# A change to a kernel

A Trainium2 kernel in raw Bass. Each change is traced through the code before it is run; then its result is given, and at the end why.

## The inputs

From the reference program:

~~~python
kernel_name = 'mk_gnn_ffn_d2_gnn_r16_b7a4e7'
~~~

The reference program's inputs, by name, type and shape:

~~~text
x: float32 [6250, 256]
src: int32 [100000]
dst: int32 [100000]
edge_attr_64: float32 [100000, 64]
L0_gnn_W_fc: float32 [256, 256]
L0_gnn_W_e: float32 [64, 256]
L0_gnn_attn_h: float32 [8, 32]
L0_gnn_attn_e: float32 [8, 32]
L0_gnn_attn_t: float32 [8, 32]
L0_gnn_bias: float32 [8, 32]
L0_ffn_sW1: float32 [256, 256]
L0_ffn_sb1: float32 [256]
L0_ffn_sW2: float32 [256, 128]
L0_ffn_sb2: float32 [128]
L0_ffn_sW3: float32 [128, 256]
L0_ffn_sb3: float32 [256]
L0_ffn_eW1: float32 [4, 256, 128]
L0_ffn_eb1: float32 [4, 128]
L0_ffn_eW2: float32 [4, 128, 64]
L0_ffn_eb2: float32 [4, 64]
L0_ffn_eW3: float32 [4, 64, 256]
L0_ffn_eb3: float32 [4, 256]
L0_ffn_gW: float32 [256, 4]
L0_ffn_gb: float32 [4]
L1_gnn_W_src: float32 [256, 256]
L1_gnn_gamma: float32 [256]
L1_gnn_beta: float32 [256]
L1_ffn_router_w: float32 [32, 256]
L1_ffn_router_b: float32 [32]
L1_ffn_W1: float32 [32, 256, 64]
L1_ffn_b1: float32 [32, 64]
L1_ffn_W2: float32 [32, 64, 256]
L1_ffn_b2: float32 [32, 256]
~~~

## The kernel

This version passes the check below. Parts that the changes do not touch are left out, as marked.

~~~python
from contextlib import ExitStack, contextmanager
import concourse.bass as bass
from concourse import mybir
fp32 = mybir.dt.float32
bf16 = mybir.dt.bfloat16
i32 = mybir.dt.int32
u32 = mybir.dt.uint32
ALU = mybir.AluOpType
ACT = mybir.ActivationFunctionType
AX = mybir.AxisListType
P = 125
N, E, D = 6250, 100000, 256
NT = N // P
ES = E // P
KD = D // 128
H0, HD = 8, 32
DE = 64
NG, SH1, SH2, EH1, EH2 = 4, 256, 128, 128, 64
NE, EH = 32, 64
HB = NE * EH // 128
# ... lines 21 to 26 stand in the diff
SKIP = 4000000
GT = 2
GC = GT * P
ds = bass.ds
def hold(eng, sem, value, pace):
    eng.wait_ge(sem, value)
    eng.sem_inc(pace, 1)
# ... lines 34 to 41 left out
def alternate(eng, n, first, rest):
    first(0, 0)
    with eng.Fori(0, (n - 1) // 2) as i:
        rest(i * 2, 0, True)
        rest(i * 2 + 1, 1, True)
    rest(n - 1, 0, False)
def program(nc, x, src, dst, edge_attr, W_fc, W_e, attn_h, attn_e, attn_t, bias, sW1, sb1, sW2, sb2, sW3, sb3,
            eW1, eb1, eW2, eb2, eW3, eb3, gW, gb, W_src, gamma, beta, router_w, router_b, W1, b1, W2, b2, out):
    ctx = ExitStack()
    def dram(name, shape, dt=fp32):
        return nc.dram_tensor(name, shape, dt, kind="Internal").ap()
    FT = dram("ft_rows", (N, D + H0))
    ETD = dram("et_rows", (N, H0))
    STARTD = dram("et_at_starts", (E, H0))
    PRED = dram("score_parts", (E, H0))
    CONTD = dram("edge_goes_on", (E,))
# ... lines 58 to 63 stand in the diff
        def ps(stack, name, shape, dt=fp32):
            return stack.enter_context(nc.psum_tensor(name, shape, dt))
        current = []
        def sem(name):
            current[-1][1].append(current[-1][0].enter_context(nc.semaphore(name)))
            return current[-1][1][-1]
        def gather_sem(name):
            return ctx.enter_context(nc.semaphore(name))
# ... lines 72 to 78 left out
                    def _(sp):
                        for one in current[-1][1]:
                            sp.sem_clear(one)
                current.pop()
        def sems(name, n):
            return [sem(f"{name}{k}") for k in range(n)]
        sem.gather = lambda name, n=1: [gather_sem(f"{name}{k}") for k in range(n)]
        pace = {e: ctx.enter_context(nc.semaphore(f"pace_{e}")) for e in ("pe", "act", "dve", "pool", "sp")}
        MEAN = sb(ctx, "MEAN", [P, NT])
        RSTD = sb(ctx, "RSTD", [P, NT])
        ST = sb(ctx, "ST", [P, NT * 6])
        ident = sb(ctx, "ident", [128, 128])
        iota = sb(ctx, "iota", [128, 128])
        below = sb(ctx, "below", [128, 128])
        ones = sb(ctx, "ones", [1, 128])
        epsc = sb(ctx, "epsc", [128, 1])
        DEG = sb(ctx, "DEG", [P, NT])
        RDEG = sb(ctx, "RDEG", [P, NT])
        FIRSTI = sb(ctx, "FIRSTI", [P, NT], i32)
        RANKI = sb(ctx, "RANKI", [P, NT], i32)
# ... lines 99 to 103 left out
        with phase(), ExitStack() as s:
            X = sb(s, "X0", [P, NT * D])
            constants(nc, sem, ident, iota, below, ones, epsc)
            embed_nodes(nc, sb, ps, sem, sems, pace, x, W_fc, attn_h, attn_t, X, ST, MEAN, RSTD, ident, epsc, FT, ETD)
        with phase():
            prepare_edges(nc, sb, ps, sem, sems, pace, src, dst, edge_attr, W_e, attn_e, ident, iota, below,
                          ETD, STARTD, PRED, CONTD, RANKD, DEG, RDEG, FIRSTI, RANKI, SRCT, RELT, BASEI)
        with phase(), ExitStack() as s:
            ACC = sb(s, "ACC0", [128, KD * NR])
            attend(nc, sb, ps, sem, sems, pace, FT, PRED, CONTD, ident, iota, SRCT, RELT, BASEI, ACC)
            rank_rows(nc, sb, ps, sem, sems, pace, "a", ident, None, ACC, RSUMD)
        X = sb(ctx, "X", [P, NT * D])
        with phase():
            add_attention(nc, sb, sem, sems, pace, x, RSUMD, RANKI, bias, X, ST)
            norm_stats(nc, sb, sem, "b", X, ST, MEAN, RSTD, epsc)
            gated_experts(nc, sb, ps, sem, sems, pace, sW1, sb1, sW2, sb2, sW3, sb3, eW1, eb1, eW2, eb2, eW3, eb3,
                          gW, gb, X, ST, MEAN, RSTD, ident, ones)
# ... lines 121 to 138 stand in the diff
        @block.gpsimd
        def _(pool):
            nc.gpsimd.memset(ident[:, :], 0.0).then_inc(set0, 1)
            nc.gpsimd.memset(below[:, :], 1.0).then_inc(set0, 1)
            nc.gpsimd.memset(ones[:, :], 1.0)
            nc.gpsimd.memset(epsc[:, :], EPS)
            nc.gpsimd.iota(iota[:, :], pattern=[[1, 128]], base=0, channel_multiplier=0,
                           allow_small_or_imprecise_dtypes=True)
            pool.wait_ge(set0, 2)
            nc.gpsimd.affine_select(out=ident[:, :], in_=ident[:, :], compare_op=ALU.not_equal, fill=1.0,
                                    base=0, pattern=[[-1, 128]], channel_multiplier=1)
            nc.gpsimd.affine_select(out=below[:, :], in_=below[:, :], compare_op=ALU.is_gt, fill=0.0,
                                    base=0, pattern=[[1, 128]], channel_multiplier=-1)
def norm_stats(nc, sb, sem, tag, X, ST, MEAN, RSTD, epsc, rows=False):
# ... lines 153 to 171 left out
            def _(act):
                act.wait_ge(stats_done, 1)
                nc.scalar.activation(SD[:, :], MV[:, :, 1], ACT.Sqrt, bias=epsc[0:P, :]).then_inc(sd_done, 1)
# ... lines 175 to 177 left out
    x_in, w_in = sem("x_in"), sem("w_in")
# ... lines 179 to 206 left out
        NGR = NT // GT
        xn = [sb(s, f"xn{k}", [P, GT, D]) for k in range(2)]
        xnT = [sb(s, f"xnT{k}", [128, GT * KD * P]) for k in range(2)]
        row = [sb(s, f"row{k}", [P, GT, WX]) for k in range(2)]
        pT = [ps(s, f"pT{k}", [128, 512]) for k in range(2)]
        pF = [[ps(s, f"pF{k}_{m}", [128, 512]) for m in range(GT)] for k in range(2)]
        xn_ready, xn_free, t_ready, xT_ready = sem("xn_ready"), sem("xn_free"), sem("xn_T"), sem("xT_ready")
# ... lines 214 to 219 left out
                def norm(g, k, more=True):
                    hold(dve, xn_free, g + 1, pace["dve"])
                    for m in range(GT):
                        i = g * GT + m
                        nc.vector.tensor_scalar(xn[k][:, m, :], X[:, ds(i * D, D)], MEAN[:, ds(i, 1)],
                                                RSTD[:, ds(i, 1)], ALU.subtract, ALU.mult).then_inc(xn_ready, 1)
# ... lines 226 to 229 left out
                def turn(g, k):
                    hold(pe, xn_ready, g * GT + GT, pace["pe"])
                    for n in range(GT * KD):
                        last = nc.tensor.transpose(pT[k][:, n * P:(n + 1) * P],
                                                   xn[k][:, n // KD, n % KD * 128:(n % KD + 1) * 128], ident[0:P, 0:P])
                    last.then_inc(t_ready, 1)
# ... lines 236 to 299 left out
            pH = ps(t, "pH", [128, 512])
# ... lines 301 to 345 left out
                def _(pe):
                    pe.wait_ge(prep, 2)
                    for b in range(ES // QB):
                        if b:
                            pe.wait_ge(qc, b)
                        nc.tensor.transpose(pQ[0:P, 0:QB], QF[:, b, :], ident[0:QB, 0:QB]).then_inc(qt, 1)
# ... lines 352 to 358 left out
                def _(sp):
                    with sp.Fori(0, NCH // 2) as g:
                        for k in range(2):
                            hold(sp, e_free[k], g + 1, pace["sp"])
                            j = (g * 2 + k) * (C * DE)
                            sp.dma_start(ebuf[k][:, :], ev[:, ds(j, C * DE)]).then_inc(e_in[k], 16)
# ... lines 365 to 443 left out
                def _(pe):
                    pe.wait_ge(tot, 1)
                    for n in range(2):
                        last = nc.tensor.matmul(pQ[0:P, n:n + 1], below[0:P, 0:P], TOT[:, n:n + 1], start=True, stop=True)
                    last.then_inc(pre, 1)
# ... lines 449 to 532 left out
def attend(nc, sb, ps, sem, sems, pace, FT, PRED, CONTD, ident, iota, SRCT, RELT, BASEI, ACC):
    NCH = ES // UT
    SL = 3
    HT = UT // 2
    RW = D + H0
    with ExitStack() as s:
# ... lines 539 to 544 left out
        SC = sb(s, "SCT", [P, H0, UT])
# ... lines 546 to 572 left out
        pL = ps(s, "apL", [128, 512])
# ... lines 574 to 579 left out
            def _(sp):
                cv = CONTD.rearrange("(c m j) -> m c j", m=UT, j=P)
                for h in range(H0):
                    sp.dma_start(CONTU[h * UT:(h + 1) * UT, 0:NCH * P].rearrange("m (c j) -> m c j", j=P), cv).then_inc(ld, 16)
                sp.wait_ge(ld, 16 * H0)
# ... lines 585 to 627 left out
        e_ready, u_ready, v_ready, x_ready = sem("scores_T"), sem("scores_U"), sem("scores_less_max"), sem("scores_exp")
# ... lines 629 to 657 left out
                def load(c, k, i, more=True):
                    hold(sp, pre_free, c + 1, pace["sp"])
                    sp.dma_start(PRE[k][:, :, :], pv[:, ds(c * UT, UT), :]).then_inc(pre_in[k], 16)
# ... lines 661 to 680 left out
                def first(c, k, i):
                    act.sem_inc(fc_ready[1], 1)
                    for step in (penalties, exponentials, chain, attention):
                        step(c)
                    penalties(c + 1)
                def finish(h, n):
                    hold(act, val_ready[h], n, pace["act"])
                    for j in range(HT):
                        r = act.snap(regs[h][j], min_val=0, max_val=N - 1)
                        nc.scalar.activation(acc[:, :, ds(r, 1)], VAL[h][:, :, j:j + 1], ACT.Copy)
# ... lines 691 to 744 left out
                def first(c, k, i):
                    for step in (scores, ends, own_shares, attention, shares_before):
                        step(c)
# ... lines 748 to 797 left out
                    nc.vector.tensor_tensor_scan(U["first"][:, :], CT[:, 0:P], CT[:, 0:P], 1.0, ALU.mult, ALU.min)
# ... lines 799 to 837 left out
                    nc.vector.tensor_tensor(R["sb"][:, :], ends_of(GQ), XA[:, 1, :], ALU.mult)
# ... lines 839 to 854 left out
                    nc.vector.tensor_tensor(U["rest"][:, :], U["a"][:, :], U["own"][:, :], ALU.subtract)
# ... lines 856 to 993 left out
        pT = [ps(s, f"pRT{tag}{k}", [128, 512]) for k in range(K)]
        W = sb(s, f"RWT{tag}", [128, KD, D])
        w_in = sem(f"rank_w_in_{tag}")
        c_ready, t_ready, r_ready, r_out = (sems(f"col_ready_{tag}", K), sems(f"rank_T_{tag}", K),
                                            sems(f"rrow_ready_{tag}", K), sems(f"rrow_out_{tag}", K))
# ... lines 999 to 1048 left out
    b_in = sem("bias_in")
# ... lines 1050 to 1056 left out
            def _(sp):
                xv = x.rearrange("(p i) d -> p (i d)", i=NT)
                sp.dma_start(X[0:112, :], xv[0:112, :], max_dma_last_dim=4096).then_inc(b_in, 16)
                sp.dma_start(X[112:P, :], xv[112:P, :], max_dma_last_dim=4096).then_inc(b_in, 16)
                sp.dma_start(BI[:, :], bias.rearrange("h d -> (h d)").partition_broadcast(P)).then_inc(b_in, 16)
                sp.wait_ge(b_in, 48)
# ... lines 1063 to 1118 left out
def gated_experts(nc, sb, ps, sem, sems, pace, sW1, sb1, sW2, sb2, sW3, sb3, eW1, eb1, eW2, eb2, eW3, eb3, gW, gb,
                  X, ST, MEAN, RSTD, ident, ones):
    NB = NG * EH2 // 128
    with ExitStack() as s:
        w_in, w_set, w_pad = sem("ffn_w_in"), sem("ffn_w_set"), sem("ffn_w_pad")
# ... lines 1124 to 1138 left out
        xn = [sb(s, f"fxn{k}", [P, D]) for k in range(GT)]
        xT = [sb(s, f"fxT{k}", [128, KD, GC]) for k in range(2)]
# ... lines 1141 to 1148 left out
        pT = ps(s, "fpT", [128, 512])
# ... lines 1150 to 1152 left out
        pO = [ps(s, f"fpO{k}", [128, 512]) for k in range(GT)]
        xn_ready, t_ready, x_ready = sem("fxn_ready"), sem("fxT_psum"), sem("fxT_ready")
        l_ready, w_ready, wt_ready, wt_copied, wb_ready, ex_ready, gx_ready = (
            sem("glogits"), sem("gweights"), sem("gwT"), sem("gwT_copied"), sem("gw_spread"), sem("gexp"), sem("gexp_in"))
        e2_ready, e2w_ready, o_ready, x_done = sem("e2_ready"), sem("e2w_ready"), sems("fout", GT), sem("x_updated")
        o_read, l_read = sems("fout_read", GT), sem("glogits_read")
# ... lines 1159 to 1199 left out
        NGR = NT // GT
        with nc.Block() as block:
# ... lines 1202 to 1217 left out
                def normed(g):
                    for m in range(GT):
                        i = g * GT + m
                        nc.vector.tensor_scalar(xn[m][:, :], X[:, ds(i * D, D)], MEAN[:, ds(i, 1)],
                                                RSTD[:, ds(i, 1)], ALU.subtract, ALU.mult).then_inc(xn_ready, 1)
# ... lines 1223 to 1255 left out
                def first(g, k):
                    normed(g)
                    gates(g)
# ... lines 1259 to 1278 left out
                def normed(g, k):
                    hold(act, t_ready, g + 1, pace["act"])
                    nc.scalar.activation(xT[k][:, :, :].rearrange("p c (k q) -> p k c q", q=P),
                                         pT[:, 0:GT * KD * P].rearrange("p (k c q) -> p k c q", c=KD, q=P),
                                         ACT.Copy).then_inc(x_ready, 1)
# ... lines 1284 to 1289 left out
                def first(g, k):
                    normed(g, k)
                    exp_gates(g)
# ... lines 1293 to 1313 left out
            def _(pe):
# ... lines 1315 to 1341 left out
                def first(g, k):
                    turn(g)
                    logits(g, k)
                def rest(g, k, more):
# ... lines 1346 to 1370 left out
                    for m in range(GT):
# ... lines 1372 to 1376 left out
                        nc.tensor.matmul(o, ones[:, 0:P], SB3[:, :], start=False, stop=False)
                    hold(pe, e2w_ready, g + 1, pace["pe"])
                    for m in range(GT):
                        a = slice(m * P, (m + 1) * P)
                        for b in range(NB):
# ... lines 1382 to 1388 stand in the diff
        GA = sb(s, "GA", [128, KD])
        BE = sb(s, "BE", [128, KD])
        Z = sb(s, "Z", [128, KD, N])
        BST = sb(s, "BST", [128, KD, NT, 6])
        BMV = sb(s, "BMV", [128, KD, 2])
        SC = sb(s, "SC", [128, KD])
        SH = sb(s, "SH", [128, KD])
        Y = [sb(s, f"mY{k}", [P, K * D]) for k in range(2)]
        idx = [sb(s, f"midx{k}", [P, K], i32) for k in range(2)]
        xn = [sb(s, f"mxn{k}", [P, D]) for k in range(K)]
        z = [sb(s, f"mz{k}", [P, D]) for k in range(K)]
        zr = [sb(s, f"zr{k}", [128, KD, P]) for k in range(K)]
        pT = [ps(s, f"mpT{k}", [128, 512]) for k in range(K)]
        w_in, y_in, y_free, idx_ready = sem("bn_w_in"), sem.gather("my_in", 2), sems("my_free", 2), sems("midx_ready", 2)
        x_ready, z_ready, t_ready, b_read = (sems("mxn_ready", K), sems("mz_ready", K), sems("mz_T", K),
                                             sems("mz_copied", K))
        with nc.Block() as block:
            @block.sync
            def _(sp):
                sp.dma_start(GA[:, :], gamma.rearrange("(k p) -> p k", p=128), allow_slow_non_contiguous=True).then_inc(w_in, 16)
                sp.dma_start(BE[:, :], beta.rearrange("(k p) -> p k", p=128), allow_slow_non_contiguous=True).then_inc(w_in, 16)
                n = 32
                for k in range(KD):
                    for q in range(4):
                        a = slice(q * NE // 4, (q + 1) * NE // 4)
# ... lines 1414 to 1422 stand in the diff
                    for k in range(2):
                        hold(pool, y_free[k], g + 1, pace["pool"])
                        nc.gpsimd.memset(Y[k][:, :], 0.0).then_inc(idx_ready[k], 1)
                        nc.gpsimd.tensor_copy(idx[k][:, :], RANKI[:, ds((g * 2 + k) * K, K)]).then_inc(idx_ready[k], 1)
                        hold(pool, idx_ready[k], g * 2 + 2, pace["pool"])
                        for m in range(K):
                            pool.indirect_dma_start(Y[k][:, m * D:(m + 1) * D], None, RSUMD[:, :],
                                                    bass.IndirectOffsetOnAxis(ap=idx[k][:, m:m + 1], axis=0),
                                                    bounds_check=N - 1, oob_is_err=False).then_inc(y_in[k], 16)
            @block.vector
            def _(dve):
                for k in range(2):
                    dve.sem_inc(y_free[k], 1)
                with dve.Fori(0, NT // (2 * K)) as g:
                    for k in range(2):
                        c5 = g * 2 + k
                        for m in range(K):
                            nc.vector.tensor_scalar(xn[m][:, :], X[:, ds((c5 * K + m) * D, D)], MEAN[:, ds(c5 * K + m, 1)],
                                                    RSTD[:, ds(c5 * K + m, 1)], ALU.subtract, ALU.mult).then_inc(x_ready[m], 1)
# ... lines 1442 to 1454 left out
            def _(act):
                with act.Fori(0, NT // K) as g:
                    for m in range(K):
                        hold(act, t_ready[m], g + 1, pace["act"])
                        nc.scalar.activation(Z[:, :, ds((g * K + m) * P, P)],
                                             pT[m][:, 0:2 * P].rearrange("p (c q) -> p c q", c=KD), ACT.Copy).then_inc(b_read[m], 1)
# ... lines 1461 to 1489 left out
            def _(act):
                act.wait_ge(agg, 1)
                nc.scalar.activation(SC[:, :], SH[:, :], ACT.Sqrt, bias=epsc[:, :]).then_inc(sq, 1)
        zr_ready, zt_ready, zx_done = sems("zr_ready", K), sems("zT_psum", K), sems("z_added", K)
        with nc.Block() as block:
# ... lines 1495 to 1506 left out
            def _(pe):
                for m in range(K):
                    pe.sem_inc(zx_done[m], 1)
# ... lines 1510 to 1517 left out
            def _(dve):
                with dve.Fori(0, NT // K) as g:
                    for m in range(K):
                        hold(dve, zt_ready[m], g + 2, pace["dve"])
                        v = X[:, ds((g * K + m) * D, D)]
                        nc.vector.tensor_tensor(v, v, pT[m][0:P, 0:D], ALU.add).then_inc(zx_done[m], 1)
# ... lines 1524 to 1703 stand in the diff
        "L1_gnn_gamma", "L1_gnn_beta", "L1_ffn_router_w", "L1_ffn_router_b", "L1_ffn_W1", "L1_ffn_b1", "L1_ffn_W2",
        "L1_ffn_b2"]
def kernel(**inputs):
# ... lines 1707 to 1720 left out
~~~

## The check

Each version is built for the chip and then run in the instruction-level simulator with its race detector on. The run must end, and the outputs must be finite and agree with the reference within bounds. A version can fail by a data race, a semaphore race, a deadlock, NaN or inf, wrong values, a read of memory that it has not written, or a refusal by the build. The simulator fills memory that was never written with NaN and refuses most reads of bytes that still belong to an earlier tile.

## Change 1, to the kernel above

~~~diff
--- before.py
+++ after.py
@@ -21,6 +21,8 @@
 NR = N + P
 QB = 100
 UT = 16
+TL = (N + NE * 127) // 128
+PW = D + 3
 EPS = 1e-5
 SLOPE = 0.2
 LOW = -1.0e30
@@ -58,6 +60,7 @@
     RANKD = dram("edge_rank", (E,))
     RSUMD = dram("sums_by_rank", (N, D))
     XND = dram("normed_rows", (N, D))
+    SORTD = dram("rows_by_expert", (TL * 128, PW))
     with ctx:
         def sb(stack, name, shape, dt=fp32):
             return stack.enter_context(nc.sbuf_tensor(name, shape, dt))
@@ -121,18 +124,24 @@
         with phase(), ExitStack() as s:
             norm_stats(nc, sb, sem, "c", X, ST, MEAN, RSTD, epsc)
             store_normed(nc, sb, sem, sems, pace, X, MEAN, RSTD, XND)
+            PADT = sb(s, "PADT", [128, PW])
+            clear_sorted(nc, sb, sem, PADT, SORTD)
             ACC = sb(s, "ACC1", [128, KD * NR])
             sum_segments(nc, sb, ps, sem, sems, pace, "b", XND, iota, SRCT, RELT, BASEI, ACC)
             rank_rows(nc, sb, ps, sem, sems, pace, "b", ident, W_src, ACC, RSUMD)
         M1 = sb(ctx, "M1", [128, KD, NE * EH])
-        M2 = sb(ctx, "M2", [128, HB, D])
+        M2 = sb(ctx, "M2", [EH + 1, NE, D])
         with phase():
-            mean_layer(nc, sb, ps, sem, sems, pace, RSUMD, RANKI, RDEG, gamma, beta, W1, W2, M1, M2, X, ST, MEAN, RSTD,
+            mean_layer(nc, sb, ps, sem, sems, pace, RSUMD, RANKI, RDEG, gamma, beta, W1, W2, b2, M1, M2, X, ST, MEAN, RSTD,
                        ident, epsc)
+        PAY = sb(ctx, "PAY", [P, NT, PW])
+        POSI = sb(ctx, "POSI", [P, NT], i32)
+        TE1 = sb(ctx, "TE1", [1, TL], i32)
+        TE2 = sb(ctx, "TE2", [1, TL], i32)
         with phase():
             norm_stats(nc, sb, sem, "d", X, ST, MEAN, RSTD, epsc)
-            top_experts(nc, sb, ps, sem, sems, pace, router_w, router_b, M1, b1, M2, b2, X, MEAN, RSTD,
-                        ident, iota, ones, out)
+            route_tokens(nc, sb, ps, sem, sems, router_w, router_b, X, MEAN, RSTD, ident, iota, below, ones, PAY, POSI, TE1, TE2)
+            expert_tiles(nc, sb, ps, sem, sems, SORTD, PAY, POSI, TE1, TE2, M1, b1, M2, ident, out)
 def constants(nc, sem, ident, iota, below, ones, epsc):
     set0 = sem("const_set")
     with nc.Block() as block:
@@ -1382,7 +1391,7 @@
                             last = nc.tensor.matmul(pO[m][0:P, 0:D], e2w[:, b, a], E3[:, b, :], start=False, stop=(b == NB - 1))
                         last.then_inc(o_ready[m], 1)
                 alternate(pe, NGR, first, rest)
-def mean_layer(nc, sb, ps, sem, sems, pace, RSUMD, RANKI, RDEG, gamma, beta, W1, W2, M1, M2, X, ST, MEAN,
+def mean_layer(nc, sb, ps, sem, sems, pace, RSUMD, RANKI, RDEG, gamma, beta, W1, W2, b2, M1, M2, X, ST, MEAN,
                RSTD, ident, epsc):
     K = 5
     with ExitStack() as s:
@@ -1414,9 +1423,9 @@
                         sp.dma_start(M1[:, k, :].rearrange("p (e h) -> p e h", h=EH)[:, a, :],
                                      W1[a, k * 128:(k + 1) * 128, :].rearrange("e p h -> p e h")).then_inc(w_in, 16)
                         n += 16
-                sp.dma_start(M2[:, :, :],
-                             W2.rearrange("e h d -> (e h) d").rearrange("(b q) d -> q b d", q=128)).then_inc(w_in, 16)
-                sp.wait_ge(w_in, n + 16)
+                sp.dma_start(M2[0:EH, :, :], W2.rearrange("e h d -> h e d")).then_inc(w_in, 16)
+                sp.dma_start(M2[EH:EH + 1, :, :], b2.rearrange("(o e) d -> o e d", o=1)).then_inc(w_in, 16)
+                sp.wait_ge(w_in, n + 32)
             @block.gpsimd
             def _(pool):
                 with pool.Fori(0, NT // (2 * K)) as g:
@@ -1524,180 +1533,337 @@
                     dve.drain()
                     for m in range(K):
                         row_stats(nc, ST, X, g * K + m)
-def top_experts(nc, sb, ps, sem, sems, pace, router_w, router_b, M1, b1, M2, b2, X, MEAN, RSTD, ident, iota, ones, out):
+def clear_sorted(nc, sb, sem, PADT, SORTD):
+    pad_set, cleared = sem("pad_rows_set"), sem("sorted_cleared")
+    with nc.Block() as block:
+        @block.vector
+        def _(dve):
+            nc.vector.memset(PADT[:, 0:PW - 1], 0.0).then_inc(pad_set, 1)
+            nc.vector.memset(PADT[:, PW - 1:PW], float(SKIP)).then_inc(pad_set, 1)
+        @block.sync
+        def _(sp):
+            sp.wait_ge(pad_set, 2)
+            sp.dma_start(SORTD.rearrange("(t p) c -> p t c", p=128),
+                         PADT[:, :].unsqueeze(1).to_broadcast([128, TL, PW])).then_inc(cleared, 16)
+            sp.wait_ge(cleared, 16)
+def route_tokens(nc, sb, ps, sem, sems, router_w, router_b, X, MEAN, RSTD, ident, iota, below, ones, PAY, POSI, TE1, TE2):
+    NGR = NT // GT
     with ExitStack() as s:
         RWN = sb(s, "RWN", [NE, D])
         RW = sb(s, "RW", [128, KD, NE])
         RB = sb(s, "RB", [1, NE])
-        MB1 = sb(s, "MB1", [128, HB])
-        MB2 = sb(s, "MB2", [NE, D])
-        OFFM = sb(s, "OFFM", [NE, NE, EH], bf16)
-        xn = [sb(s, f"txn{k}", [P, D]) for k in range(GT)]
-        xT = [sb(s, f"txT{k}", [128, KD, GC]) for k in range(2)]
-        LG = sb(s, "LG", [P, GT, NE])
-        T8 = sb(s, "T8", [P, GT, 8])
-        I8 = sb(s, "I8", [P, GT, 8], u32)
-        IF = sb(s, "IF", [P, GT])
-        OH = sb(s, "OH", [P, GT, NE])
-        OT = [sb(s, f"OT{k}", [NE, GC]) for k in range(2)]
-        OTB = [sb(s, f"OTB{k}", [NE, GC], bf16) for k in range(2)]
-        hid = sb(s, "hid", [128, HB, GC])
-        O = [sb(s, f"O{k}", [P, D]) for k in range(GT)]
-        pT = ps(s, "tpT", [128, 512])
-        pL = ps(s, "tpL", [128, 512])
-        pH = [ps(s, f"tpH{k}", [128, 512]) for k in range(4)]
-        NGR = NT // GT
-        pO = [ps(s, f"tpO{k}", [128, 512]) for k in range(GT)]
-        w_in, o_set, rt = sem("tw_in"), sem("offm_set"), sem("router_T")
-        xn_ready, t_ready, x_ready, l_ready, oh_ready, ot_ready, ot_copied = (
-            sem("txn_ready"), sem("txT_psum"), sem("txT_ready"), sem("logits"), sem("onehot_ready"), sem("onehot_T"),
-            sem("onehot_Tcopied"))
-        h_ready, h_read = sems("hid_psum", 4), sems("hid_read", 4)
-        o_ready, O_ready, O_out = sems("tout", GT), sems("O_ready", GT), sems("O_out", GT)
+        ONEM = sb(s, "ONEM", [P, P])
+        IDF = sb(s, "IDF", [P, NT])
+        IDEC = sb(s, "IDEC", [P, NE])
+        FIRST = sb(s, "FIRSTM", [P, NE * NT])
+        xn = [sb(s, f"rxn{k}", [P, GT, D]) for k in range(2)]
+        xT = [sb(s, f"rxT{k}", [128, KD, GC]) for k in range(2)]
+        LG = sb(s, "LGA", [P, NT, NE])
+        HOTE = sb(s, "HOTE", [P, NE, NT])
+        CUM = sb(s, "CUM", [P, NE, NT])
+        MX = sb(s, "MXA", [P, NT])
+        CNT = sb(s, "CNTE", [P, NE])
+        TLS = sb(s, "TLS", [P, NE])
+        CTL = sb(s, "CTL", [P, NE])
+        OFFS = sb(s, "OFFS", [P, NE])
+        UNE = sb(s, "UNE", [P, NE])
+        POSF = sb(s, "POSF", [P, NT])
+        TEF = sb(s, "TEF", [1, TL])
+        TEG = sb(s, "TEG", [1, TL])
+        pT = [ps(s, f"rpT{k}", [128, 512]) for k in range(2)]
+        pL = [ps(s, f"rpL{k}", [128, 512]) for k in range(2)]
+        pC = ps(s, "rpC", [128, 512])
+        w_in, rt, rw_ready, id_set = sem("rw_in"), sem("router_T"), sem("router_Tcopied"), sem("ids_set")
+        xn_ready, t_ready, x_ready, l_ready, l_read = (sem("rxn_ready"), sem("rxT_psum"), sem("rxT_ready"),
+                                                       sem("rlogits"), sem("rlogits_read"))
+        cnt_ready, pre_ready, pay_ready = sem("expert_counts"), sem("expert_prefix"), sem("payload_rows")
         with nc.Block() as block:
             @block.sync
             def _(sp):
-                sp.dma_start(MB1[:, :], b1.rearrange("e h -> (e h)").rearrange("(b q) -> q b", q=128),
-                             allow_slow_non_contiguous=True).then_inc(w_in, 16)
                 sp.dma_start(RWN[:, :], router_w[:, :]).then_inc(w_in, 16)
                 sp.dma_start(RB[:, :], router_b.rearrange("(o e) -> o e", o=1)).then_inc(w_in, 16)
-                sp.dma_start(MB2[:, :], b2[:, :]).then_inc(w_in, 16)
-                sp.wait_ge(w_in, 64)
+                sp.wait_ge(w_in, 32)
             @block.gpsimd
             def _(pool):
-                nc.gpsimd.memset(OFFM[:, :, :], LOW).then_inc(o_set, 1)
-                pool.wait_ge(o_set, 1)
-                nc.gpsimd.affine_select(out=OFFM[:, :, :], in_=OFFM[:, :, :], compare_op=ALU.not_equal, fill=0.0, base=0,
-                                        pattern=[[-1, NE], [0, EH]], channel_multiplier=1)
+                nc.gpsimd.memset(ONEM[:, :], 1.0).then_inc(id_set, 1)
+                nc.gpsimd.memset(FIRST[:, :], 1.0).then_inc(id_set, 1)
+                nc.gpsimd.iota(IDF[:, :], pattern=[[1, NT]], base=0, channel_multiplier=NT,
+                               allow_small_or_imprecise_dtypes=True).then_inc(id_set, 1)
+                nc.gpsimd.iota(IDEC[:, :], pattern=[[-1, NE]], base=NE, channel_multiplier=0,
+                               allow_small_or_imprecise_dtypes=True).then_inc(id_set, 1)
+                pool.wait_ge(id_set, 4)
+                nc.gpsimd.memset(FIRST[:, :].rearrange("p (e i) -> p e i", i=NT)[:, :, 0], 0.0).then_inc(id_set, 1)
+            @block.scalar
+            def _(act):
+                act.wait_ge(id_set, 5)
+                nc.scalar.activation(PAY[:, :, D], MEAN[:, :], ACT.Copy)
+                nc.scalar.activation(PAY[:, :, D + 1], RSTD[:, :], ACT.Copy)
+                nc.scalar.activation(PAY[:, :, PW - 1], IDF[:, :], ACT.Copy).then_inc(pay_ready, 1)
+                for g in range(NGR):
+                    k = g % 2
+                    act.wait_ge(t_ready, g + 1)
+                    if g >= 2:
+                        act.wait_ge(l_ready, g - 1)
+                    nc.scalar.activation(xT[k][:, :, :].rearrange("p c (k q) -> p k c q", q=P),
+                                         pT[k][:, 0:GT * KD * P].rearrange("p (k c q) -> p k c q", c=KD, q=P),
+                                         ACT.Copy).then_inc(x_ready, 1)
+                    nc.scalar.activation(PAY[:, g * GT:(g + 1) * GT, 0:D],
+                                         X[:, g * GT * D:(g + 1) * GT * D].rearrange("p (m d) -> p m d", d=D),
+                                         ACT.Copy).then_inc(pay_ready, 1)
             @block.tensor
             def _(pe):
-                pe.wait_ge(w_in, 64)
+                pe.wait_ge(w_in, 32)
                 for c in range(KD):
-                    last = nc.tensor.transpose(pT[:, c * NE:(c + 1) * NE], RWN[:, c * 128:(c + 1) * 128], ident[0:NE, 0:NE])
+                    last = nc.tensor.transpose(pT[0][:, c * NE:(c + 1) * NE], RWN[:, c * 128:(c + 1) * 128], ident[0:NE, 0:NE])
                 last.then_inc(rt, 1)
-            @block.vector
-            def _(dve):
-                dve.wait_ge(rt, 1)
-                nc.vector.tensor_copy(RW[:, :, :], pT[:, 0:KD * NE].rearrange("p (c e) -> p c e", e=NE))
-        with nc.Block() as block:
-            @block.vector
-            def _(dve):
-                def route(g, k):
-                    for m in range(GT):
-                        i = g * GT + m
-                        nc.vector.tensor_scalar(xn[m][:, :], X[:, ds(i * D, D)], MEAN[:, ds(i, 1)],
-                                                RSTD[:, ds(i, 1)], ALU.subtract, ALU.mult).then_inc(xn_ready, 1)
-                    hold(dve, l_ready, g + 1, pace["dve"])
-                    nc.vector.tensor_copy(LG[:, :, :], pL[0:P, 0:GT * NE].rearrange("p (k e) -> p k e", e=NE))
-                    dve.drain()
-                    for m in range(GT):
-                        nc.vector.max(T8[:, m, :], LG[:, m, :])
-                    dve.drain()
-                    for m in range(GT):
-                        nc.vector.max_index(I8[:, m, :], T8[:, m, :], LG[:, m, :])
-                    dve.drain()
-                    nc.vector.tensor_copy(IF[:, :], I8[:, :, 0])
-                    dve.drain()
-                    nc.vector.tensor_tensor(OH[:, :, :], iota[0:P, 0:NE].unsqueeze(1).to_broadcast([P, GT, NE]),
-                                            IF[:, :].unsqueeze(2).to_broadcast([P, GT, NE]), ALU.is_equal).then_inc(oh_ready, 1)
-                    hold(dve, ot_ready, g + 1, pace["dve"])
-                    nc.vector.tensor_copy(OTB[k][:, :], pL[0:NE, 256:256 + GC])
-                    nc.vector.tensor_copy(OT[k][:, :], pL[0:NE, 256:256 + GC]).then_inc(ot_copied, 1)
-                def rest(g, k, more):
-                    if more:
-                        route(g + 1, 1 - k)
-                    for m in range(GT):
-                        hold(dve, o_ready[m], g + 1, pace["dve"])
-                        hold(dve, O_out[m], g * 16 + 16, pace["dve"])
-                        nc.vector.scalar_tensor_tensor(O[m][:, :], pO[m][0:P, 0:D], 0.0, X[:, ds((g * GT + m) * D, D)],
-                                                       ALU.max, ALU.add).then_inc(O_ready[m], 1)
-                alternate(dve, NGR, route, rest)
-            @block.scalar
-            def _(act):
-                def normed(g, k):
-                    hold(act, t_ready, g + 1, pace["act"])
-                    nc.scalar.activation(xT[k][:, :, :].rearrange("p c (k q) -> p k c q", q=P),
-                                         pT[:, 0:GT * KD * P].rearrange("p (k c q) -> p k c q", c=KD, q=P),
-                                         ACT.Copy).then_inc(x_ready, 1)
-                def rest(g, k, more):
-                    for b in range(HB):
-                        if b == HB // 2 and more:
-                            normed(g + 1, 1 - k)
-                        hold(act, h_ready[b % 4], g * (HB // 4) + b // 4 + 1, pace["act"])
-                        nc.scalar.activation(hid[:, b, :], pH[b % 4][:, 0:GC], ACT.Relu,
-                                             bias=MB1[:, b:b + 1]).then_inc(h_read[b % 4], 1)
-                alternate(act, NGR, normed, rest)
-            @block.tensor
-            def _(pe):
-                for b in range(4):
-                    pe.sem_inc(h_read[b], 1)
-                for m in range(GT):
-                    pe.sem_inc(O_ready[m], 1)
+                pe.wait_ge(rw_ready, 1)
                 def turn(g):
-                    hold(pe, xn_ready, g * GT + GT, pace["pe"])
+                    k = g % 2
+                    pe.wait_ge(xn_ready, (g + 1) * GT)
+                    if g >= 2:
+                        pe.wait_ge(x_ready, g - 1)
                     for m in range(GT):
                         for c in range(KD):
-                            last = nc.tensor.transpose(pT[:, (m * KD + c) * P:(m * KD + c + 1) * P],
-                                                       xn[m][:, c * 128:(c + 1) * 128], ident[0:P, 0:P])
+                            last = nc.tensor.transpose(pT[k][:, (m * KD + c) * P:(m * KD + c + 1) * P],
+                                                       xn[k][:, m, c * 128:(c + 1) * 128], ident[0:P, 0:P])
                     last.then_inc(t_ready, 1)
-                def logits(g, k):
-                    hold(pe, x_ready, g + 1, pace["pe"])
+                turn(0)
+                for g in range(NGR):
+                    k = g % 2
+                    if g + 1 < NGR:
+                        turn(g + 1)
+                    pe.wait_ge(x_ready, g + 1)
+                    if g >= 2:
+                        pe.wait_ge(l_read, g - 1)
                     for m in range(GT):
-                        o = pL[0:P, m * NE:(m + 1) * NE]
+                        o = pL[k][0:P, m * NE:(m + 1) * NE]
                         for c in range(KD):
                             nc.tensor.matmul(o, xT[k][:, c, m * P:(m + 1) * P], RW[:, c, :], start=(c == 0), stop=False)
                         last = nc.tensor.matmul(o, ones[:, 0:P], RB[:, :], start=False, stop=True)
                     last.then_inc(l_ready, 1)
-                def choice(g):
-                    hold(pe, oh_ready, g + 1, pace["pe"])
+                pe.wait_ge(cnt_ready, 1)
+                pe.wait_ge(id_set, 1)
+                nc.tensor.matmul(pC[0:P, 0:NE], below[0:P, 0:P], CNT[:, :], start=True, stop=True)
+                nc.tensor.matmul(pC[0:P, NE:2 * NE], ONEM[:, :], CNT[:, :], start=True, stop=True).then_inc(pre_ready, 1)
+            @block.vector
+            def _(dve):
+                dve.wait_ge(rt, 1)
+                nc.vector.tensor_copy(RW[:, :, :], pT[0][:, 0:KD * NE].rearrange("p (c e) -> p c e", e=NE)).then_inc(rw_ready, 1)
+                def norm(g):
+                    k = g % 2
+                    if g >= 2:
+                        dve.wait_ge(t_ready, g - 1)
                     for m in range(GT):
-                        last = nc.tensor.transpose(pL[0:NE, 256 + m * P:256 + (m + 1) * P], OH[:, m, :], ident[0:P, 0:P])
-                    last.then_inc(ot_ready, 1)
-                def first(g, k):
-                    turn(g)
-                    logits(g, k)
-                    choice(g)
-                def hidden(g, k, b):
-                    hold(pe, h_read[b % 4], g * (HB // 4) + b // 4 + 1, pace["pe"])
-                    o = pH[b % 4][:, 0:GC]
-                    nc.tensor.matmul(o, OFFM[:, 2 * b:2 * b + 2, :].rearrange("p e h -> p (e h)"), OTB[k][:, :],
-                                     start=True, stop=False)
-                    for c in range(KD):
-                        last = nc.tensor.matmul(o, M1[:, c, b * 128:(b + 1) * 128], xT[k][:, c, :],
-                                                start=False, stop=(c == KD - 1))
-                    last.then_inc(h_ready[b % 4], 1)
-                def rest(g, k, more):
-                    hold(pe, ot_copied, g + 1, pace["pe"])
-                    for b in range(HB):
-                        if b == HB // 4 and more:
-                            turn(g + 1)
-                        if b == HB - 2 and more:
-                            logits(g + 1, 1 - k)
-                        hidden(g, k, b)
-                    for m in range(GT):
-                        a = slice(m * P, (m + 1) * P)
-                        o = pO[m][0:P, 0:D]
-                        if m and more:
-                            choice(g + 1)
-                        hold(pe, O_ready[m], g + 1, pace["pe"])
-                        nc.tensor.matmul(o, OT[k][:, a], MB2[:, :], start=True, stop=False)
-                        for b in range(HB):
-                            if m == 0:
-                                hold(pe, h_read[b % 4], g * (HB // 4) + b // 4 + 2, pace["pe"])
-                            last = nc.tensor.matmul(o, hid[:, b, a], M2[:, b, :], start=False, stop=(b == HB - 1))
-                        last.then_inc(o_ready[m], 1)
-                alternate(pe, NGR, first, rest)
+                        i = g * GT + m
+                        nc.vector.tensor_scalar(xn[k][:, m, :], X[:, i * D:(i + 1) * D], MEAN[:, i:i + 1],
+                                                RSTD[:, i:i + 1], ALU.subtract, ALU.mult).then_inc(xn_ready, 1)
+                norm(0)
+                for g in range(NGR):
+                    if g + 1 < NGR:
+                        norm(g + 1)
+                    dve.wait_ge(l_ready, g + 1)
+                    nc.vector.tensor_copy(LG[:, g * GT:(g + 1) * GT, :],
+                                          pL[g % 2][0:P, 0:GT * NE].rearrange("p (k e) -> p k e", e=NE)).then_inc(l_read, 1)
+                dve.drain()
+                def over_experts(v):
+                    return v[:, :].unsqueeze(2).to_broadcast([P, NT, NE])
+                nc.vector.tensor_reduce(MX[:, :], LG[:, :, :], AX.X, ALU.max)
+                dve.drain()
+                nc.vector.tensor_tensor(LG[:, :, :], LG[:, :, :], over_experts(MX), ALU.is_equal)
+                dve.drain()
+                dve.wait_ge(id_set, 5)
+                nc.vector.tensor_tensor(LG[:, :, :], LG[:, :, :], IDEC[:, :].unsqueeze(1).to_broadcast([P, NT, NE]), ALU.mult)
+                dve.drain()
+                nc.vector.tensor_reduce(MX[:, :], LG[:, :, :], AX.X, ALU.max)
+                dve.drain()
+                nc.vector.tensor_tensor(HOTE[:, :, :].rearrange("p e i -> p i e"), LG[:, :, :], over_experts(MX), ALU.is_equal)
+                dve.drain()
+                nc.vector.tensor_tensor_scan(CUM[:, :, :].rearrange("p e i -> p (e i)"), FIRST[:, :],
+                                             HOTE[:, :, :].rearrange("p e i -> p (e i)"), 0.0, ALU.mult, ALU.add)
+                dve.drain()
+                nc.vector.tensor_copy(CNT[:, :], CUM[:, :, NT - 1]).then_inc(cnt_ready, 1)
+                nc.vector.memset(UNE[:, :], 1.0)
+                dve.wait_ge(pre_ready, 1)
+                nc.vector.tensor_scalar(TLS[:, :], pC[0:P, NE:2 * NE], 127.0, 1.0 / 128, ALU.add, ALU.mult)
+                dve.drain()
+                nc.vector.tensor_scalar(TLS[:, :], TLS[:, :], 0.5 - 1.0 / 256, None, ALU.subtract)
+                dve.drain()
+                nc.vector.tensor_scalar(TLS[:, :], TLS[:, :], 12582912.0, None, ALU.add)
+                dve.drain()
+                nc.vector.tensor_scalar(TLS[:, :], TLS[:, :], 12582912.0, None, ALU.subtract)
+                dve.drain()
+                nc.vector.tensor_tensor_scan(CTL[:, :], UNE[:, :], TLS[:, :], 0.0, ALU.mult, ALU.add)
+                dve.drain()
+                nc.vector.tensor_tensor(OFFS[:, :], CTL[:, :], TLS[:, :], ALU.subtract)
+                dve.drain()
+                nc.vector.tensor_scalar(OFFS[:, :], OFFS[:, :], 128.0, 1.0, ALU.mult, ALU.subtract)
+                dve.drain()
+                nc.vector.tensor_tensor(OFFS[:, :], OFFS[:, :], pC[0:P, 0:NE], ALU.add)
+                dve.drain()
+                nc.vector.tensor_tensor(CUM[:, :, :], CUM[:, :, :], OFFS[:, :].unsqueeze(2).to_broadcast([P, NE, NT]), ALU.add)
+                dve.drain()
+                nc.vector.tensor_tensor(CUM[:, :, :], CUM[:, :, :], HOTE[:, :, :], ALU.mult)
+                dve.drain()
+                nc.vector.tensor_reduce(POSF[:, :], CUM[:, :, :].rearrange("p e i -> p i e"), AX.X, ALU.add)
+                dve.drain()
+                nc.vector.tensor_copy(POSI[:, :], POSF[:, :])
+                HL = TL // 2
+                ge = HOTE[0:1, :, :].rearrange("p e i -> p (e i)")[:, 0:HL * NE].rearrange("p (j e) -> p j e", e=NE)
+                for q in range(2):
+                    nc.vector.tensor_tensor(ge, iota[0:1, q * HL:(q + 1) * HL].unsqueeze(2).to_broadcast([1, HL, NE]),
+                                            CTL[0:1, :].unsqueeze(1).to_broadcast([1, HL, NE]), ALU.is_ge)
+                    dve.drain()
+                    nc.vector.tensor_reduce(TEF[:, q * HL:(q + 1) * HL], ge, AX.X, ALU.add)
+                    dve.drain()
+                nc.vector.tensor_scalar(TEG[:, :], TEF[:, :], float(NE - 1), float(EH), ALU.min, ALU.mult)
+                dve.drain()
+                nc.vector.tensor_copy(TE1[:, :], TEG[:, :])
+                nc.vector.tensor_scalar(TEF[:, :], TEG[:, :], float(D // EH), None, ALU.mult)
+                dve.drain()
+                nc.vector.tensor_copy(TE2[:, :], TEF[:, :])
+def expert_tiles(nc, sb, ps, sem, sems, SORTD, PAY, POSI, TE1, TE2, M1, b1, M2, ident, out):
+    S = 4
+    RG = 16
+    with ExitStack() as s:
+        B1B = sb(s, "B1B", [128, NE * EH])
+        T = [sb(s, f"sT{k}", [128, PW]) for k in range(S)]
+        ID = [sb(s, f"sID{k}", [128, 1], i32) for k in range(S)]
+        xn = [sb(s, f"sxn{k}", [128, D]) for k in range(S)]
+        xT = [sb(s, f"sxT{k}", [128, KD * 128]) for k in range(2)]
+        h = [sb(s, f"sh{k}", [128, EH]) for k in range(2)]
+        hT = [sb(s, f"shT{k}", [EH + 1, 128]) for k in range(2)]
+        O = [sb(s, f"sO{k}", [128, D]) for k in range(S)]
+        pT = [ps(s, f"spT{k}", [128, 512]) for k in range(2)]
+        pH = [ps(s, f"spH{k}", [128, 512]) for k in range(2)]
+        pR = [ps(s, f"spR{k}", [128, 512]) for k in range(2)]
+        pO = [ps(s, f"spO{k}", [128, 512]) for k in range(2)]
+        b_in, one_set = sem("b1_in"), sem("hT_ones")
+        put = sem.gather("tokens_sorted")[0]
+        out_done = sem.gather("rows_out", S)
+        t_in = sems("sorted_in", S)
+        xn_ready, t_ready, x_ready = sem("sxn_ready"), sem("sxT_psum"), sem("sxT_ready")
+        h_psum, h_ready, r_psum, r_ready = sem("sh_psum"), sem("sh_ready"), sem("shT_psum"), sem("shT_ready")
+        o_psum, o_ready = sem("so_psum"), sem("so_ready")
+        with nc.Block() as block:
             @block.sync
             def _(sp):
-                ov = out.rearrange("(p i) d -> p i d", i=NT)
-                for k in range(GT):
-                    sp.sem_inc(O_out[k], 16)
-                with sp.Fori(0, NT // GT) as g:
-                    for k in range(GT):
-                        hold(sp, O_ready[k], g + 2, pace["sp"])
-                        sp.dma_start(ov[:, ds(g * GT + k, 1), :].rearrange("p o d -> p (o d)"), O[k][:, :]).then_inc(O_out[k], 16)
-                for k in range(GT):
-                    sp.wait_ge(O_out[k], 16 * (NT // GT + 1))
+                sp.dma_start(B1B[:, :], b1.rearrange("e h -> (e h)").partition_broadcast(128)).then_inc(b_in, 16)
+                sp.wait_ge(put, 16 * NT)
+                for j in range(TL):
+                    if j >= S:
+                        sp.wait_ge(o_ready, j - S + 1)
+                    sp.dma_start(T[j % S][:, :], SORTD[j * 128:(j + 1) * 128, :]).then_inc(t_in[j % S], 16)
+                sp.wait_ge(b_in, 16)
+            @block.gpsimd
+            def _(pool):
+                for i in range(NT):
+                    pool.indirect_dma_start(SORTD[:, :], bass.IndirectOffsetOnAxis(ap=POSI[:, i:i + 1], axis=0),
+                                            PAY[:, i, :], None).then_inc(put, 16)
+                for j in range(TL):
+                    pool.wait_ge(o_ready, j + 1)
+                    pool.indirect_dma_start(out[:, :], bass.IndirectOffsetOnAxis(ap=ID[j % S][:, :], axis=0),
+                                            O[j % S][:, :], None, bounds_check=N - 1, oob_is_err=False).then_inc(out_done[j % S], 16)
+                for k in range(S):
+                    pool.wait_ge(out_done[k], 16 * ((TL - k + S - 1) // S))
+            @block.tensor
+            def _(pe):
+                regs1 = [pe.alloc_register(f"te1_{m}") for m in range(RG)]
+                regs2 = [pe.alloc_register(f"te2_{m}") for m in range(RG)]
+                def turn(j):
+                    pe.wait_ge(xn_ready, j + 1)
+                    if j >= 2:
+                        pe.wait_ge(x_ready, j - 1)
+                    for c in range(KD):
+                        last = nc.tensor.transpose(pT[j % 2][:, c * 128:(c + 1) * 128], xn[j % S][:, c * 128:(c + 1) * 128],
+                                                   ident[:, :])
+                    last.then_inc(t_ready, 1)
+                def first_layer(j):
+                    if j % RG == 0:
+                        pe.load(regs1, TE1[0:1, j:j + RG])
+                    r = pe.snap(regs1[j % RG], min_val=0, max_val=(NE - 1) * EH)
+                    pe.wait_ge(x_ready, j + 1)
+                    if j >= 2:
+                        pe.wait_ge(h_ready, j - 1)
+                    for c in range(KD):
+                        last = nc.tensor.matmul(pH[j % 2][:, 0:EH], xT[j % 2][:, c * 128:(c + 1) * 128], M1[:, c, ds(r, EH)],
+                                                start=(c == 0), stop=(c == KD - 1))
+                    last.then_inc(h_psum, 1)
+                def turn_hidden(j):
+                    pe.wait_ge(h_ready, j + 1)
+                    if j >= 2:
+                        pe.wait_ge(r_ready, j - 1)
+                    nc.tensor.transpose(pR[j % 2][0:EH, 0:128], h[j % 2][:, :], ident[:, :]).then_inc(r_psum, 1)
+                def second_layer(j):
+                    if j % RG == 0:
+                        pe.load(regs2, TE2[0:1, j:j + RG])
+                    r = pe.snap(regs2[j % RG], min_val=0, max_val=(NE - 1) * D)
+                    pe.wait_ge(r_ready, j + 1)
+                    if j >= 2:
+                        pe.wait_ge(o_ready, j - 1)
+                    nc.tensor.matmul(pO[j % 2][:, 0:D], hT[j % 2][:, :],
+                                     M2[:, :, :].rearrange("h e d -> h (e d)")[:, ds(r, D)],
+                                     start=True, stop=True).then_inc(o_psum, 1)
+                pe.wait_ge(one_set, 2)
+                for j in range(TL + 3):
+                    if j < TL:
+                        turn(j)
+                    if 0 <= j - 1 < TL:
+                        first_layer(j - 1)
+                    if 0 <= j - 2 < TL:
+                        turn_hidden(j - 2)
+                    if 0 <= j - 3 < TL:
+                        second_layer(j - 3)
+            @block.scalar
+            def _(act):
+                for j in range(TL + 2):
+                    if j < TL:
+                        act.wait_ge(t_ready, j + 1)
+                        if j >= 2:
+                            act.wait_ge(h_psum, j - 1)
+                        nc.scalar.activation(xT[j % 2][:, :], pT[j % 2][:, 0:KD * 128], ACT.Copy).then_inc(x_ready, 1)
+                    n = j - 2
+                    if 0 <= n < TL:
+                        act.wait_ge(r_psum, n + 1)
+                        if n >= 2:
+                            act.wait_ge(o_psum, n - 1)
+                        else:
+                            act.wait_ge(one_set, 2)
+                        nc.scalar.activation(hT[n % 2][0:EH, :], pR[n % 2][0:EH, 0:128], ACT.Relu).then_inc(r_ready, 1)
+            @block.vector
+            def _(dve):
+                for k in range(2):
+                    nc.vector.memset(hT[k][EH:EH + 1, :], 1.0).then_inc(one_set, 1)
+                regs = [dve.alloc_register(f"tb1_{m}") for m in range(RG)]
+                dve.wait_ge(b_in, 16)
+                def norm(j):
+                    dve.wait_ge(t_in[j % S], 16 * (j // S + 1))
+                    if j >= S:
+                        dve.wait_ge(t_ready, j - S + 1)
+                    v = T[j % S]
+                    nc.vector.tensor_scalar(xn[j % S][:, :], v[:, 0:D], v[:, D:D + 1], v[:, D + 1:D + 2],
+                                            ALU.subtract, ALU.mult).then_inc(xn_ready, 1)
+                def hidden(j):
+                    if j % RG == 0:
+                        dve.load(regs, TE1[0:1, j:j + RG])
+                    r = dve.snap(regs[j % RG], min_val=0, max_val=(NE - 1) * EH)
+                    dve.wait_ge(h_psum, j + 1)
+                    if j >= 2:
+                        dve.wait_ge(r_psum, j - 1)
+                    nc.vector.tensor_tensor(h[j % 2][:, :], pH[j % 2][:, 0:EH], B1B[:, ds(r, EH)], ALU.add).then_inc(h_ready, 1)
+                def finish(j):
+                    if j >= S:
+                        dve.wait_ge(out_done[j % S], 16 * (j // S))
+                    nc.vector.tensor_copy(ID[j % S][:, :], T[j % S][:, PW - 1:PW])
+                    dve.wait_ge(o_psum, j + 1)
+                    nc.vector.scalar_tensor_tensor(O[j % S][:, :], pO[j % 2][:, 0:D], 0.0, T[j % S][:, 0:D],
+                                                   ALU.max, ALU.add).then_inc(o_ready, 1)
+                for j in range(TL + 3):
+                    if j < TL:
+                        norm(j)
+                    if 0 <= j - 1 < TL:
+                        hidden(j - 1)
+                    if 0 <= j - 3 < TL:
+                        finish(j - 3)
 _INS = ["x", "src", "dst", "edge_attr_64", "L0_gnn_W_fc", "L0_gnn_W_e", "L0_gnn_attn_h", "L0_gnn_attn_e", "L0_gnn_attn_t",
         "L0_gnn_bias", "L0_ffn_sW1", "L0_ffn_sb1", "L0_ffn_sW2", "L0_ffn_sb2", "L0_ffn_sW3", "L0_ffn_sb3", "L0_ffn_eW1",
         "L0_ffn_eb1", "L0_ffn_eW2", "L0_ffn_eb2", "L0_ffn_eW3", "L0_ffn_eb3", "L0_ffn_gW", "L0_ffn_gb", "L1_gnn_W_src",
~~~

### Trace

1. Hunks in order.
   - Constants: `TL = (6250 + 32*127) // 128` = 10314 // 128 = 80; `PW` = 259.
   - DRAM `SORTD` has 10240 rows of 259.
   - Phase "c" gains `PADT` and `clear_sorted`. `M2` becomes `[65, 32, 256]`. `PAY`, `POSI`, `TE1` and `TE2` are added. `top_experts` becomes `route_tokens` and `expert_tiles`.
   - `mean_layer` takes `b2` and loads `M2` by two DMAs on `w_in`.
   - New: `clear_sorted` (`pad_set`, `cleared`), `route_tokens` (5 PSUM tiles) and `expert_tiles` (8 PSUM tiles, `S` = 4, `RG` = 16).

2. `M2` load. `M2[0:EH]` takes W2 as h, e, d and `M2[64:65]` takes b2. The wait is `n + 32`, which is 32 + 8·16 + 32 = 192 for 2 + 8 + 2 DMAs. It is the full count, so both parts have landed.

3. Space. The printed small tiles in `ctx` come to about 4.4 KB.
   - `mean_layer`: X 51200 + M1 16384 + M2 32768 + locals about 77968 + 4452 = 182772 bytes.
   - Route phase: 51200 + 16384 + 32768 + PAY 51800 + 840 + 4452 = 157444, plus locals 37612 = 195056 bytes.
   - The Trainium skill's SBUF page gives about 208 KiB usable, 212992 bytes. About 17.9 KB remains for `SRCT`, `RELT` and `BASEI`, whose lines are left out. Two tables of ES = 800 words per partition would be 6.4 KB. The total cannot be formed exactly, and the printed part does not overflow.
   - PSUM: 2 + 2 + 1 banks, then exactly 8.

4. `clear_sorted`. Two memsets raise `pad_set` to 2, and SP waits for 2. The source repeats with step 0 and the destination names each row once. `wait_ge(cleared, 16)` precedes the end of the block. A pad row is 256 zeros, mean 0, rstd 0, id 4000000.

5. Router weights. The transpose writes `pT[0]`, `rt` releases DVE, and `rw_ready` 1 holds PE before `turn(0)` reuses the bank.
   - g=0: `norm(0)`, `norm(1)`; PE `turn(0)`, `turn(1)`, then `x_ready` 1.
   - g=2: `norm(2)` waits `t_ready` 1; `turn(2)` waits `xn_ready` 6 and `x_ready` 1; ACT writes `xT[0]` after `l_ready` 1; logits wait `l_read` 1.
   - g=24: `turn(24)` waits `x_ready` 23; ACT waits `t_ready` 25 and `l_ready` 23.
   Every slot reuse is two groups apart, with the matching count.

6. Do the two logits groups in one `pL` bank disturb each other? m=0 ends before m=1 starts; `start` clears only bits, not data. In `pC` each group is one matmul on its own columns, and DVE reads after `pre_ready`. No sum is lost.

7. Pool setup. Could `pe.wait_ge(id_set, 1)` pass before `ONEM` is set? `cnt_ready` comes first, and DVE raised it only after `dve.wait_ge(id_set, 5)`, so all five Pool writes are done. The second FIRST memset follows `pool.wait_ge(id_set, 4)`.

8. Choosing the expert. `LG` becomes 1 at the maximum, then is multiplied by `IDEC` = 32 − e. The maximum picks the lowest tied e, and `HOTE` holds one 1 per token. Each dependent DVE pair has a `drain`, as the vector page's stale-read warning demands.

9. Counts and places. The scan computes `FIRST*state + HOTE` and resets at i = 0 of each expert. `below[k, m]` is 1 for m > k, so `pC[0:P, 0:NE]` sums the lower partitions. The other matmul gives totals.
   - Rounding: c = 0 gives 127/128 − 0.496 = 0.496, rounded to 0. c = 1 gives 1 − 0.496 = 0.504, rounded to 1. c = 128 gives 1.992 − 0.496 = 1.496, rounded to 1. c = 129 gives 1.504, rounded to 2. This is the ceiling.
   - Position = 128·(exclusive tiles) − 1 + prefix + inclusive rank: unique, first value 0. The sum of tiles is at most 80, so the last row is below 10240.

10. Tile experts. `ge` uses 40·32 = 1280 of HOTE's 1600 elements, after CUM's read is drained. Counting `j >= CTL[e]` gives the expert of tile j. The minimum with 31 covers unused tiles. `TE1` = 64e, `TE2` = 256e. TEF is overwritten only after the drain behind TEG.

11. Payload. Columns 0:256 hold X, then MEAN, RSTD and p·50 + i. Every `PAY` column is written. `pay_ready` has no waiter; is Pool's read ordered? The scatter is in the next Block, and the passing `constants` likewise leaves `ones` without an increment for later Blocks. The boundary orders it.

12. Scatter. 50 indirect DMAs raise `put` to 800, and SP waits 800 before any load of sorted rows. Indices are unique within each DMA and across them. No order among the scatters is needed for disjoint rows. How the detector resolves indirect destinations is not shown.

13. Expert pipeline, all engines.
   - j=0: load T[0], `norm(0)`, `turn(0)`, ACT `xT[0]`.
   - j=1: `norm(1)`, `turn(1)`, `first_layer(0)` with `x_ready` 1, `hidden(0)` with `h_psum` 1.
   - j=2: PE `turn(2)` needs `x_ready` 1; ACT needs `h_psum` 1, then `r_psum` 1 for `hT[0]`. PE's `turn_hidden(0)` needs `h_ready` 1, already given.
   - j=3: `second_layer(0)` needs `r_ready` 1; `finish(0)` needs `o_psum` 1.
   - j=4: SP needs `o_ready` 1, given by `finish(0)` at DVE's trip 3. No cycle.
   - j=40: `norm` waits t_in[0] 176 and `t_ready` 37; load 40 waits `o_ready` 37, from trip 39.
   - Tail: ACT runs to n = 79, PE and DVE to j = 82, `finish(79)`.

14. Slot reuse. `xT` waits `h_psum` n−1, `h` waits `r_psum` n−1, `hT` waits `o_psum` n−1, and `pH`, `pR`, `pO` wait their readers. T's last reader is `finish`, whose `o_ready` gates the load. `ID` and `O` wait `out_done[j % 4]` at `16*(j//4)`, the full count of earlier DMAs on that slot. ID's copy precedes the incrementing instruction in DVE's FIFO, and DRAIN separates them on the engine.

15. Operands. Row 64 of `hT` is memset at a quadrant start, and `one_set` 2 holds PE; ACT writes only rows 0:64. K = 65 matches `M2`. STT has one PSUM input. `relu(pO) + X` equals the old output. The register loads cover 5·16 = 80 entries. PE allocates 32 registers; the Trainium skill does not state a limit.

16. Output. Real ids reach each row once; pad id 4000000 is dropped by `bounds_check=N - 1`. Final waits are 16·20 on each slot.

17. Weighing. No fault follows from a printed line. The riskiest access is the sorted-row load, closed by `sp.wait_ge(put, 16 * NT)`; reuse of `ID`/`O` is closed by `dve.wait_ge(out_done[j % S], 16 * (j // S))`. Residual risks are register pressure, the unseen tables' space, and the detector's view of scatters. The forecast is a pass.

Verdict before the run: it passes the check (chance of passing: 72 in 100).

### Result

The version passed the check. It also gave the right result on a Trainium2 chip.

## Why change 1 passed

A near version was refused by the build:

~~~text
AssertionError: ran out of SBUF while allocating tensor Z (dt.float32[128, 2, 6250]); need 50000B, have 45528B (base=183816, top=229344)
  line 1882, in kernel: program(nc, *args)
  line 139, in program: mean_layer(nc, sb, ps, sem, sems, pace, RSUMD, RANKI, RDEG, gamma, beta, W1, W2, b2, M1, M2, X, ST, MEAN, RSTD,
  line 1400, in mean_layer: Z = sb(s, "Z", [128, KD, N])
  line 66, in sb: return stack.enter_context(nc.sbuf_tensor(name, shape, dt))
~~~

From that version to this one:

~~~diff
--- before.py
+++ after.py
@@ -132,11 +132,11 @@
         M1 = sb(ctx, "M1", [128, KD, NE * EH])
         M2 = sb(ctx, "M2", [EH + 1, NE, D])
+        with phase():
+            mean_layer(nc, sb, ps, sem, sems, pace, RSUMD, RANKI, RDEG, gamma, beta, W1, W2, b2, M1, M2, X, ST, MEAN, RSTD,
+                       ident, epsc)
         PAY = sb(ctx, "PAY", [P, NT, PW])
         POSI = sb(ctx, "POSI", [P, NT], i32)
         TE1 = sb(ctx, "TE1", [1, TL], i32)
         TE2 = sb(ctx, "TE2", [1, TL], i32)
-        with phase():
-            mean_layer(nc, sb, ps, sem, sems, pace, RSUMD, RANKI, RDEG, gamma, beta, W1, W2, b2, M1, M2, X, ST, MEAN, RSTD,
-                       ident, epsc)
         with phase():
             norm_stats(nc, sb, sem, "d", X, ST, MEAN, RSTD, epsc)
@@ -1569,5 +1569,4 @@
         UNE = sb(s, "UNE", [P, NE])
         POSF = sb(s, "POSF", [P, NT])
-        GE = sb(s, "GEJ", [1, TL, NE])
         TEF = sb(s, "TEF", [1, TL])
         TEG = sb(s, "TEG", [1, TL])
@@ -1709,9 +1708,12 @@
                 dve.drain()
                 nc.vector.tensor_copy(POSI[:, :], POSF[:, :])
-                nc.vector.tensor_tensor(GE[:, :, :], iota[0:1, 0:TL].unsqueeze(2).to_broadcast([1, TL, NE]),
-                                        CTL[0:1, :].unsqueeze(1).to_broadcast([1, TL, NE]), ALU.is_ge)
-                dve.drain()
-                nc.vector.tensor_reduce(TEF[:, :], GE[:, :, :], AX.X, ALU.add)
-                dve.drain()
+                HL = TL // 2
+                ge = HOTE[0:1, :, :].rearrange("p e i -> p (e i)")[:, 0:HL * NE].rearrange("p (j e) -> p j e", e=NE)
+                for q in range(2):
+                    nc.vector.tensor_tensor(ge, iota[0:1, q * HL:(q + 1) * HL].unsqueeze(2).to_broadcast([1, HL, NE]),
+                                            CTL[0:1, :].unsqueeze(1).to_broadcast([1, HL, NE]), ALU.is_ge)
+                    dve.drain()
+                    nc.vector.tensor_reduce(TEF[:, q * HL:(q + 1) * HL], ge, AX.X, ALU.add)
+                    dve.drain()
                 nc.vector.tensor_scalar(TEG[:, :], TEF[:, :], float(NE - 1), float(EH), ALU.min, ALU.mult)
                 dve.drain()
~~~

SBUF space could most easily have broken, and statement order keeps it right: `PAY = sb(ctx, "PAY", [P, NT, PW])`, `POSI`, `TE1` and `TE2` now follow the phase that calls `mean_layer`. They take 51800 + 200 + 320 + 320 = 52640 bytes per partition.

In the near version they came first, so they were live when `Z` (50000 B) was asked for with 45528 B left (229344 − 183816). Without them the base is about 131,150 and about 98,200 B are free. `Z` and the tiles after it need 77952 B.

The other hunks matter too, though no run isolates them. In the route phase the base is about 183800 again. The locals of `route_tokens` sum to 37612 B, giving 221412. The removed `GE` (80·32·4 = 10240 B) would give 231652, above 229344, so a second refusal was likely (not run). Reusing `HOTE` in two halves of 1280 of its 1600 elements avoids that; `dve.drain()` separates each write, reduce and rewrite.

The deciding rule comes from the message and the code: every tile still open on its stack counts against the top when the next is allocated.

The trace in hindsight. The forecast was right. Step 3 came nearest: its 182772 and 195056 recount correctly, and it kept `PAY` out of the `mean_layer` sum, but it never named the allocation order as the protection, and step 17 called the sorted-row load riskiest.

Step 3 rested on left-out lines for `SRCT`, `RELT` and `BASEI`. The message's base now likely puts the unseen part at 9972 B beyond a 16384 B scratch, leaving 7932 B in the route phase.

Step 14 is false in "DRAIN separates them on the engine": `finish` has no `dve.drain()`, and the vector page says the automatic DRAIN is "not a data-visibility fence". The stated FIFO order remains.

The pass settles the doubts about PE registers and the detector's view of the scatters.

To carry over. When a change adds large tiles that outlive a phase, sum SBUF at each phase's peak with the tiles open at that statement, and check whether the new ones are allocated before or after the phase with the largest locals.
